# A change to a kernel

A Trainium2 kernel in Tile for eight cores. Each change is traced through the code before it is run; then its result is given, and at the end why.

## The inputs

From the reference program:

~~~python
kernel_name = 'mk_hybrid_d1_jaxref_r8_a8eea0'
~~~

The reference program's inputs, by name, type and shape, before any split over the cores:

~~~text
L0_attn_a_x: bfloat16 [1, 2048, 128]
L0_attn_a_Wq: bfloat16 [128, 128]
L0_attn_a_bq: bfloat16 [128]
L0_attn_a_Wk: bfloat16 [128, 8]
L0_attn_a_bk: bfloat16 [8]
L0_attn_a_Wv: bfloat16 [128, 8]
L0_attn_a_bv: bfloat16 [8]
L0_attn_a_Wo: bfloat16 [128, 128]
L0_attn_a_bo: bfloat16 [128]
L0_attn_b_W_toP: bfloat16 [128, 64]
L0_attn_b_W_U: bfloat16 [128, 64, 4]
L0_attn_b_W_F: bfloat16 [128, 64]
L0_attn_b_W_V: bfloat16 [64, 4]
L0_attn_b_W_lam: bfloat16 [64, 64]
L0_attn_b_B_mat: bfloat16 [64, 64]
L0_attn_b_C_mat: bfloat16 [64, 64]
L0_attn_b_W_fromP: bfloat16 [64, 128]
L0_ffn_sim_matrix: bfloat16 [128, 16]
L0_ffn_gates: bfloat16 [16]
L0_ffn_q_proj: bfloat16 [16, 128, 128]
L0_ffn_k_proj: bfloat16 [16, 128, 128]
L0_ffn_v_proj: bfloat16 [16, 128, 128]
L0_ffn_o_proj: bfloat16 [16, 128, 128]
~~~

## The kernel

This version passes the check below. Parts that the changes do not touch are left out, as marked.

~~~python
import numpy as np
import ml_dtypes
import concourse.bass as bass
import concourse.tile as tile
from concourse import mybir
from concourse.kernels.custom_comms.mesh import tile_mesh_allgather_device
F32 = mybir.dt.float32
F32R = mybir.dt.float32r
F16 = mybir.dt.float16
BF = mybir.dt.bfloat16
ALU = mybir.AluOpType
ACTF = mybir.ActivationFunctionType
AX = mybir.AxisListType
GROUPS = [list(range(8))]
T, D, NB = 2048, 128, 16
E = 16
def input_shard_spec():
    return {}
def _tables():
    bf = ml_dtypes.bfloat16
    half = 4
    theta = (10000.0 ** (-np.arange(half, dtype=np.float32) / half)).astype(np.float32)
# ... lines 23 to 36 left out
    tri64 = (k % 64 <= q).astype(np.float32)
# ... lines 38 to 44 left out
    return c(idf), c(csz), c(cb), c(mk.astype(bf))
def rev(ap):
    dims = [list(d) for d in ap.ap]
    st, n = dims[-1]
    dims[-1] = [-st, n]
    return bass.AP(ap.tensor, ap.offset + st * (n - 1), dims)
def bc(ap, shape):
    return ap.to_broadcast(list(shape))
def exact(tc, I, out, tabs):
    nc = tc.nc
    V, S, PE, SP = nc.vector, nc.scalar, nc.tensor, nc.sync
    cf_d, csz_d, mk_d = tabs
    from contextlib import ExitStack
    with ExitStack() as es:
        cp = es.enter_context(tc.sbuf_pool(name="x_const", bufs=1))
        wk = es.enter_context(tc.sbuf_pool(name="x_work", bufs=1))
        pp = es.enter_context(tc.psum_pool(name="x_ps", bufs=1))
        def load(src, shape, name, stage=True):
            t = cp.tile(list(shape), F32, name="x_" + name)
            if not stage:
                SP.dma_start(out=t[:], in_=src)
                return t
            b = wk.tile(list(shape), BF, name="xb_" + name, tag="xb", bufs=2)
            SP.dma_start(out=b[:], in_=src)
            V.tensor_copy(out=t[:], in_=b[:])
            return t
        X = load(I["attn_a_x"][0, :, :].rearrange("(b p) c -> p b c", p=128), (128, NB, 128), "x")
        idf = load(cf_d[:, :], (128, 128), "idf", False)
        cs = load(csz_d[:, 8:24, :], (128, NB, 8), "cs", False)
        ops = pp.tile([128, 2048], F32, name="x_big", tag="S")
        band = cp.tile([128, 31, 128], BF, name="x_band")
        tri = wk.tile([128, 128], BF, name="x_tri")
        trf = wk.tile([128, 128], F32, name="x_trf")
        SP.dma_start(out=tri[:], in_=mk_d[:, 0, 7, :])
        V.tensor_copy(out=trf[:], in_=tri[:])
# ... lines 80 to 82 left out
        V.tensor_scalar(out=band[:, 15, :], in0=ops[:, 0:128], scalar1=0.5, scalar2=-3.0e38, op0=ALU.is_lt, op1=ALU.mult)
        c = cp.tile([128, 4], F32, name="x_eps")
        V.memset(c[:, 0:1], 1e-5)
        V.memset(c[:, 1:2], 1e-12)
        ind = cp.tile([128, 16], F32, name="x_ind")
        V.tensor_reduce(out=ind[:], in_=idf[:].rearrange("p (h d) -> p h d", d=8), axis=AX.X, op=ALU.add)
        def sqrt_inv(o, v, bias, scale=1.0):
            S.activation(out=o, in_=v, func=ACTF.Ln, scale=scale, bias=bias)
            S.activation(out=o, in_=o, func=ACTF.Exp, scale=-0.5)
        def norm(b):
            xb = wk.tile([128, 128], F32, name="x_xb")
            V.tensor_copy(out=xb[:].unsqueeze(1), in_=X[:, bass.ds(b, 1), :])
            s6 = wk.tile([128, 6], F32, name="x_s6")
            mv = wk.tile([128, 2], F32, name="x_mv")
            V.bn_stats(out=s6[:], in_=xb[:])
            V.bn_aggr(out=mv[:], in_=s6[:])
            sqrt_inv(mv[:, 1:2], mv[:, 1:2], c[:, 0:1])
            xn = wk.tile([128, 128], F32, name="x_xn")
            V.tensor_scalar(out=xn[:], in0=xb[:], scalar1=mv[:, 0:1], scalar2=mv[:, 1:2], op0=ALU.subtract, op1=ALU.mult)
            return xb, xn, tr(xn[:], "x_xnT")
        def tr(src, name):
            t_ps = pp.tile([128, 512], F32, name="x_t", tag="T", bufs=2)
            PE.transpose(t_ps[:, 0:128], src, idf[:])
            t = wk.tile([128, 128], F32, name=name)
            V.tensor_copy(out=t[:], in_=t_ps[:, 0:128])
            return t
        def softmax_av(qT, KT, Vv, width, scale, b):
            for j in range(4):
                PE.matmul(ops[:, j * 512:(j + 1) * 512], lhsT=qT, rhs=KT[:, j * 512:(j + 1) * 512], start=True, stop=True)
            P = wk.tile([128, NB, 128], F32, name="x_P")
# ... lines 113 to 116 left out
            m = wk.tile([128, 2], F32, name="x_m")
            V.tensor_reduce(out=m[:, 0:1], in_=P2, axis=AX.X, op=ALU.max)
            V.tensor_scalar(out=m[:, 1:2], in0=m[:, 0:1], scalar1=-1.0, scalar2=None, op0=ALU.mult)
            l = wk.tile([128, 1], F32, name="x_l")
            S.activation(out=P2, in_=P2, func=ACTF.Exp, bias=m[:, 1:2], accum_out=l[:])
            V.reciprocal(out=l[:], in_=l[:])
            PT = wk.tile([128, NB, 128], F32, name="x_PT")
            for j in range(4):
                t_ps = pp.tile([128, 512], F32, name="x_t4", tag="T", bufs=2)
# ... lines 126 to 128 left out
            o_ps = pp.tile([128, 512], F32, name="x_o", tag="O")
            for j in range(NB):
                PE.matmul(o_ps[:, 0:width], lhsT=PT[:, j, :], rhs=Vv[:, j, :], start=(j == 0), stop=(j == NB - 1))
            o = wk.tile([128, 128], F32, name="x_ob")
            V.tensor_scalar(out=o[:, 0:width], in0=o_ps[:, 0:width], scalar1=l[:], scalar2=None, op0=ALU.mult)
            return o
        def mm(lhsT, rhs, n, rows=128):
            p = pp.tile([128, 512], F32, name="x_w", tag="W")
            PE.matmul(p[0:rows, 0:n], lhsT=lhsT, rhs=rhs, start=True, stop=True)
            return p[0:rows, 0:n]
        with ExitStack() as st:
            ap_ = st.enter_context(tc.sbuf_pool(name="x_att", bufs=1))
            Wb = ap_.tile([128, 272], BF, name="x_Wb")
            W = ap_.tile([128, 272], F32, name="x_W")
            bb = ap_.tile([128, 272], BF, name="x_bb")
            bi = ap_.tile([128, 272], F32, name="x_bi")
# ... lines 145 to 149 left out
            Qa = ap_.tile([128, NB, 128], F32, name="x_Qa")
            KTa = ap_.tile([128, 2048], F32, name="x_KTa")
            Va = ap_.tile([128, NB, 8], F32, name="x_Va")
            with tc.For_i(0, NB, 1) as b:
                _, _, xnT = norm(b)
                r = wk.tile([128, 18, 8], F32, name="x_r")
                V.tensor_tensor(out=r[:].rearrange("p a b -> p (a b)"), in0=mm(xnT[:], W[:, 0:144], 144), in1=bi[:, 0:144], op=ALU.add)
                rr = wk.tile([128, 2, 17, 4], F32, name="x_rr")
                cb_ = wk.tile([128, 1, 8], F32, name="x_cb")
# ... lines 159 to 165 left out
                k16 = wk.tile([128, 16, 8], F32, name="x_k16")
# ... lines 167 to 169 left out
            with tc.For_i(0, NB, 1) as b:
                qb = wk.tile([128, 128], F32, name="x_qb")
                V.tensor_copy(out=qb[:].unsqueeze(1), in_=Qa[:, bass.ds(b, 1), :])
                qT = tr(qb[:], "x_qT")
                ob = wk.tile([128, 128], F32, name="x_oa")
                with tc.For_i(0, 16, 1) as h:
                    qh = wk.tile([128, 128], F32, name="x_qh")
# ... lines 177 to 180 left out
                y = wk.tile([128, 128], F32, name="x_y")
                V.tensor_tensor(out=y[:], in0=mm(oT[:], W[:, 144:272], 128), in1=bi[:, 144:272], op=ALU.add)
                V.tensor_tensor(out=X[:, bass.ds(b, 1), :], in0=X[:, bass.ds(b, 1), :], in1=y[:].unsqueeze(1), op=ALU.add)
        def ffn():
            with ExitStack() as st:
                fp = st.enter_context(tc.sbuf_pool(name="x_ffn", bufs=1))
                Wf = {}
                for nm in "qkvo":
                    Wf[nm] = fp.tile([128, E, 128], F32, name="x_W" + nm)
                    b_ = wk.tile([128, E, 128], BF, name="xb_p", tag="xb", bufs=2)
                    SP.dma_start(out=b_[:], in_=I["ffn_%s_proj" % nm][:, :, :].rearrange("e c h -> c e h"))
                    V.tensor_copy(out=Wf[nm][:], in_=b_[:])
                simb = fp.tile([128, E], BF, name="x_simb")
                gb = fp.tile([128, E], BF, name="x_gb")
                SP.dma_start(out=simb[:], in_=I["ffn_sim_matrix"][:, :])
                SP.dma_start(out=gb[:], in_=bc(I["ffn_gates"][:].unsqueeze(0), (128, E)))
                simf = fp.tile([128, E], F32, name="x_simf")
                sq = fp.tile([128, E], F32, name="x_sq")
                sg = fp.tile([128, E], F32, name="x_sg")
                ones = fp.tile([128, 128], F32, name="x_ones")
# ... lines 201 to 208 left out
                QTf = fp.tile([128, 2048], F32, name="x_QTf")
                KTf = fp.tile([128, 2048], F32, name="x_KTf")
                Vf = fp.tile([128, NB, 128], F32, name="x_Vf")
                RWf = fp.tile([128, NB, E], F32, name="x_RWf")
                with tc.For_i(0, NB, 1) as b:
                    _, xn, xnT = norm(b)
                    xq = wk.tile([128, 128], F32, name="x_sqr")
                    ri = wk.tile([128, 4], F32, name="x_ri")
# ... lines 217 to 219 left out
                    lg = wk.tile([128, E], F32, name="x_lg")
                    V.scalar_tensor_tensor(out=lg[:], in0=mm(xnT[:], simf[:], E), scalar=ri[:, 0:1], in1=sg[:], op0=ALU.mult, op1=ALU.subtract)
                    m8 = wk.tile([128, 8], F32, name="x_m8")
# ... lines 223 to 226 left out
                    ex = wk.tile([128, E], F32, name="x_ex")
                    S.activation(out=ex[:], in_=lg[:], func=ACTF.Exp, bias=ri[:, 1:2])
                    tm = wk.tile([128, E], F32, name="x_tm")
# ... lines 230 to 232 left out
                    rw = wk.tile([128, E], F32, name="x_rw")
# ... lines 234 to 237 left out
                    acc = wk.tile([128, 3, 128], F32, name="x_acc")
                    V.memset(acc[:], 0.0)
                    for e in range(E):
                        p = pp.tile([128, 512], F32, name="x_p3", tag="W")
# ... lines 242 to 249 left out
                with tc.For_i(0, NB, 1) as b:
                    qT = wk.tile([128, 128], F32, name="x_qT2")
# ... lines 252 to 254 left out
                    rw = wk.tile([128, 1, E], F32, name="x_rw2")
                    V.tensor_copy(out=rw[:], in_=RWf[:, bass.ds(b, 1), :])
                    y = wk.tile([128, 128], F32, name="x_y2")
# ... lines 258 to 263 left out
        with ExitStack() as st:
            sp_ = st.enter_context(tc.sbuf_pool(name="x_ssm", bufs=1))
            def ld(src, shape, name):
                t = sp_.tile(list(shape), F32, name="x_" + name)
                b_ = wk.tile(list(shape), BF, name="xb_" + name, tag="xb", bufs=2)
                SP.dma_start(out=b_[:], in_=src)
                V.tensor_copy(out=t[:], in_=b_[:])
                return t
            Wt = ld(I["attn_b_W_toP"][:, :], (128, 64), "toP")
            WF = ld(I["attn_b_W_F"][:, :], (128, 64), "WF")
            U = ld(I["attn_b_W_U"][:, :, :].rearrange("d p a -> d (p a)"), (128, 256), "U")
# ... lines 275 to 280 left out
            us = sp_.tile([128, 64], F32, name="x_us")
            V.tensor_reduce(out=us[:], in_=U[:].rearrange("d (p a) -> d p a", a=4), axis=AX.X, op=ALU.add)
            V.tensor_tensor(out=Wt[:], in0=Wt[:], in1=us[:], op=ALU.add)
            car = sp_.tile([64, 1], F32, name="x_car")
            V.memset(car[:], 0.0)
            def sigm(src, name):
                g = wk.tile([64, 128], F32, name=name)
                V.tensor_scalar(out=g[:], in0=src, scalar1=-80.0, scalar2=None, op0=ALU.max)
                S.activation(out=g[:], in_=g[:], func=ACTF.Exp, scale=-1.0)
                V.tensor_scalar(out=g[:], in0=g[:], scalar1=1.0, scalar2=None, op0=ALU.add)
                V.reciprocal(out=g[:], in_=g[:])
                return g
            with tc.For_i(0, NB, 1) as b:
                xb, _, xnT = norm(b)
                t = wk.tile([64, 128], F32, name="x_tt")
# ... lines 296 to 298 left out
                s = wk.tile([64, 128], F32, name="x_s")
# ... lines 300 to 302 left out
                y = wk.tile([128, 128], F32, name="x_y3")
# ... lines 304 to 306 left out
        Xb = cp.tile([128, NB, 128], BF, name="x_Xb")
        V.tensor_copy(out=Xb[:], in_=X[:])
        SP.dma_start(out=out[0, :, :].rearrange("(b p) c -> p b c", p=128), in_=Xb[:])
def kernel(tc, ins, outs):
    nc = tc.nc
    V, S, G, PE, SP = nc.vector, nc.scalar, nc.gpsimd, nc.tensor, nc.sync
    out = outs[0]
    I = {k.replace("L0_", ""): v for k, v in ins.items()}
# ... lines 315 to 322 left out
    total = gpool.tile([1, 1], mybir.dt.int32, name="total")
    es = ExitStack()
    with es:
        cp = es.enter_context(tc.sbuf_pool(name="const", bufs=1))
        wk = es.enter_context(tc.sbuf_pool(name="work", bufs=2))
        one = es.enter_context(tc.sbuf_pool(name="one", bufs=1))
# ... lines 329 to 331 left out
        xo = cp.tile([128, 2, 128], BF, name="xo")
        x_sb = cp.tile([128, NB, 128], BF, name="x_sb")
        cb = cp.tile([128, 384], BF, name="cb")
        Wraw = cp.tile([128, 212], BF, name="Wraw")
        bia = cp.tile([128, 356], BF, name="bia")
        csz = cp.tile([128, 24, 8], F32, name="csz")
        identf_t = cp.tile([128, 128], F32, name="identf")
        S.preload_act_table_set("natural_log_exp_and_others")
        S.dma_start(out=cb[:], in_=cb_d[:, :])
        S.dma_start(out=Wraw[:, 20:148], in_=I["attn_a_Wq"][:, :])
        S.dma_start(out=Wraw[:, 0:8], in_=I["attn_a_Wk"][:, :])
# ... lines 343 to 349 left out
        sim = cp.tile([128, E], BF, name="sim")
        SP.dma_start(out=sim[:], in_=I["ffn_sim_matrix"][:, :])
        ET = mybir.EngineType
# ... lines 353 to 357 left out
        cenf = cp.tile([128, 128], F32, name="cenf")
        ident = cb[:, 0:128]
        cen = cb[:, 128:256]
        tri64 = cb[:, 256:384]
        Wo = cp.tile([128, 128], BF, name="Wo")
        WU = cp.tile([128, 64, 4], BF, name="WU")
        WV = cp.tile([128, 256], BF, name="WV")
        WtF = cp.tile([128, 128], BF, name="WtF")
        W64 = cp.tile([64, 64 + 64 + 64 + 128], BF, name="W64")
        hot = cp.tile([128, 16], F32, name="hot")
        lamB = cp.tile([128, 128], BF, name="lamB")
        G.memset(lamB[:], 0.0)
        mask = cp.tile([128, 2, 8, 128], BF, name="mask")
        Wp = {}
        for nm in ("q", "k", "v", "o"):
            Wp[nm] = cp.tile([128, E, 128], BF, name="Wp_" + nm)
        def warmer(pool, tag="warm"):
            w = pool.tile([128, 512], F32, name="warm", tag=tag)
            def run(n):
                for _ in range(n):
                    PE.matmul(w[:], lhsT=ident, rhs=x_sb[:, 0:4, :].rearrange("p a b -> p (a b)"), start=True, stop=True)
            return run
        eps = cp.tile([128, 4], F32, name="eps")
        ones_b = cp.tile([128, 128], BF, name="ones_b")
        ones_f = cp.tile([128, 128], F32, name="ones_f")
        QTOK = cp.tile([128, 16, 64], BF, name="QTOK")
        KZ = cp.tile([128, 25, 64], BF, name="KZ")
        VZ = cp.tile([128, 24, 34], F32R, name="VZ")
        KT = cp.tile([128, 9, 128], BF, name="KT")
        KT2 = cp.tile([128, 9, 128], BF, name="KT2")
        QT = cp.tile([128, 1024], BF, name="QT")
# ... lines 389 to 396 left out
        G.memset(VZ[:].bitcast(F32), 0.0)
        G.tensor_copy(out=VZ[:, 0:8, 16:17], in_=bc(ones_f[:, 0:1].unsqueeze(1), (128, 8, 1)))
        G.tensor_copy(out=VZ[:, 8:24, 33:34], in_=bc(ones_f[:, 0:1].unsqueeze(1), (128, 16, 1)))
        wq3 = Wraw[:, 20:148].rearrange("p (h d) -> p h d", d=8)
        psA = es.enter_context(ExitStack())
        pS = psA.enter_context(tc.psum_pool(name="pS", bufs=2))
        pO = psA.enter_context(tc.psum_pool(name="pO", bufs=1))
        xT = cp.tile([128, NB, 128], BF, name="xT")
        st = cp.tile([128, NB, 6], F32, name="st")
        Wc_ps = pS.tile([128, 1024], F32, name="Wc_ps", tag="S")
        Wc = cp.tile([128, 212], BF, name="Wc")
        Wl = cp.tile([128, 212], BF, name="Wl")
        Wcf = cp.tile([128, 212], F32, name="Wcf")
        for i in range(4):
            xT_ps = pO.tile([128, 1024], BF, name="xT_ps%d" % i, tag="o%d" % i)
            for j in range(4):
                PE.transpose(xT_ps[:, j * 128:(j + 1) * 128], x_sb[:, 4 * i + j, :], ident)
            if i == 2:
                S.copy(out=Wc[:], in_=Wc_ps[:, 0:212])
                S.copy(out=Wcf[:], in_=Wc_ps[:, 0:212])
                G.tensor_tensor(out=Wl[:], in0=Wcf[:], in1=Wc[:], op=ALU.subtract)
            S.copy(out=xT[:, 4 * i:4 * i + 4, :], in_=xT_ps[:, 0:512].rearrange("p (b c) -> p b c", c=128))
            if i == 1:
                pidP = nc.partition_id(engines=[ET.PE])
# ... lines 421 to 426 left out
        d1 = cp.tile([128, NB], F32, name="d1")
        d2 = cp.tile([128, NB], F32, name="d2")
        rz = cp.tile([128, 24], F32, name="rz")
        V.tensor_tensor(out=d1[:], in0=st[:, :, 1], in1=st[:, :, 4], op=ALU.subtract)
        V.tensor_tensor(out=d2[:], in0=st[:, :, 2], in1=st[:, :, 5], op=ALU.add)
        V.scalar_tensor_tensor(out=d1[:], in0=d1[:], scalar=32.0, in1=d1[:], op0=ALU.mult, op1=ALU.mult)
        V.tensor_tensor(out=d2[:], in0=d2[:], in1=d1[:], op=ALU.add)
        S.activation(out=d1[:], in_=d2[:], func=ACTF.Ln, scale=1.0 / 128.0, bias=eps[:, 0:1])
        S.activation(out=rz[:, 8:24], in_=d1[:], func=ACTF.Exp, scale=-0.5)
        S.activation(out=rz[:, 0:8], in_=rev(d1[:, 0:8]), func=ACTF.Exp, scale=-0.5)
        kv_ps = pS.tile([128, 1024], F32, name="kv_ps", tag="S")
        kv3 = kv_ps[:, 0:480].rearrange("p (b c) -> p b c", c=20)
        first = list(range(8, 20)) + list(range(8))
        for zs, W in ((first, Wc), (first, Wl), (range(20, 24), Wc), (range(20, 24), Wl)):
            for z in zs:
                b = 7 - z if z < 8 else z - 8
                PE.matmul(kv3[:, z, 0:20], lhsT=xT[:, b, :], rhs=W[:, 0:20], start=(z == 8 and W is Wc), stop=(W is Wl), skip_group_check=True)
        xTo = cp.tile([128, 2, 128], BF, name="xTo")
        for k in range(2):
            V.tensor_copy(out=xTo[:, k:k + 1, :], in_=xT[:, bass.ds(offs[k], 1), :])
        rso = cp.tile([128, 2], F32, name="rso")
        cso = cp.tile([128, 2, 8], F32, name="cso")
# ... lines 449 to 453 left out
        q_ps = pO.tile([128, 512], F32, name="q_ps", tag="o1")
        for k in range(2):
            PE.matmul(q_ps[:, k * 192:(k + 1) * 192], lhsT=xTo[:, k, :], rhs=Wc[:, 20:212], start=True, stop=False)
            PE.matmul(q_ps[:, k * 192:(k + 1) * 192], lhsT=xTo[:, k, :], rhs=Wl[:, 20:212], start=False, stop=True)
        for k in range(2):
            G.tensor_copy(out=cso[:, k:k + 1, :], in_=csz[:, bass.ds(offs[k] + 8, 1), :])
        simf = cp.tile([128, E], F32, name="simf")
        sim2 = cp.tile([128, E], F32, name="sim2")
        simn = cp.tile([128, E], F32, name="simn")
        simc = cp.tile([128, E], F32, name="simc")
        G.tensor_copy(out=simf[:], in_=sim[:])
        G.tensor_tensor(out=sim2[:], in0=simf[:], in1=simf[:], op=ALU.mult)
        for k in range(2):
            G.tensor_copy(out=rso[:, k:k + 1], in_=rz[:, bass.ds(offs[k] + 8, 1)])
        warm_up = warmer(pO, "o2")
        ss_ps = pO.tile([128, 512], F32, name="ss_ps", tag="o3")
        PE.matmul(ss_ps[:, 0:E], lhsT=ones_f[:], rhs=sim2[:], start=True, stop=True)
        warm_up(7)
        kv = cp.tile([128, 24, 12], F32, name="kv")
        vz = cp.tile([128, 24, 8], F32, name="vz")
        qn = cp.tile([128, 2, 192], F32, name="qn")
        qt = cp.tile([128, 2, 2, 16, 4], F32, name="qt")
        kr = cp.tile([128, 24, 2, 4], F32, name="kr")
        Vw = cp.tile([128, 17, 34], F32R, name="Vw")
        Vd = cp.tile([128, 2, 34], F32R, name="Vd")
        q0 = qn[:, :, 0:128].rearrange("p k (h d) -> p k h d", d=8)
        qr0 = qn[:, :, 128:192].rearrange("p k (h d) -> p k h d", d=4)
        def qsb(k):
            V.scalar_tensor_tensor(out=qn[:, k, :], in0=q_ps[:, k * 192:(k + 1) * 192], scalar=rso[:, k:k + 1], in1=bia[:, 20:212], op0=ALU.mult, op1=ALU.add)
        V.tensor_tensor(out=kv[:], in0=kv3[:, :, 0:12], in1=bc(rz[:].unsqueeze(2), (128, 24, 12)), op=ALU.mult)
        S.copy(out=vz[:], in_=kv3[:, :, 12:20])
        S.activation(out=sim2[:], in_=ss_ps[:, 0:E], func=ACTF.Ln, bias=eps[:, 1:2])
        S.activation(out=sim2[:], in_=sim2[:], func=ACTF.Exp, scale=-0.5)
        V.tensor_tensor(out=kv[:], in0=kv[:], in1=bc(bia[:, 0:12].unsqueeze(1), (128, 24, 12)), op=ALU.add)
        qsb(0)
        V.tensor_tensor(out=kr[:, :, 0, :], in0=kv[:, :, 0:4], in1=csz[:, :, 0:4], op=ALU.mult)
        V.tensor_tensor(out=kr[:, :, 1, :], in0=kv[:, :, 8:12], in1=csz[:, :, 4:8], op=ALU.mult)
        qsb(1)
        V.tensor_tensor(out=kv[:, :, 0:4], in0=kr[:, :, 0, :], in1=kr[:, :, 1, :], op=ALU.add)
        V.tensor_tensor(out=qt[:, 0], in0=q0[:, :, :, 0:4], in1=bc(cso[:, :, 0:4].unsqueeze(2), (128, 2, 16, 4)), op=ALU.mult)
        V.tensor_tensor(out=qt[:, 1], in0=qr0, in1=bc(cso[:, :, 4:8].unsqueeze(2), (128, 2, 16, 4)), op=ALU.mult)
        zr = ((0, 8, 0), (8, 24, 24))
        for a, b, c in zr:
            V.tensor_copy(out=KZ[:, a:b, c:c + 16].rearrange("p s (r d) -> p s r d", d=8),
                          in_=bc(kv[:, a:b, 0:8].unsqueeze(2), (128, b - a, 2, 8)))
        for a, b, c in zr:
            V.tensor_tensor(out=KZ[:, a:b, c + 16:c + 24], in0=kv[:, a:b, 0:8], in1=KZ[:, a:b, c:c + 8], op=ALU.subtract)
        V.tensor_tensor(out=q0[:, :, :, 0:4], in0=qt[:, 0], in1=qt[:, 1], op=ALU.add)
        for k in range(2):
            c = 24 * k
            V.tensor_copy(out=QTOK[:, :, c:c + 8], in_=q0[:, k])
            S.copy(out=QTOK[:, :, c + 16:c + 24], in_=q0[:, k])
        kx = cp.tile([64, 64], BF, name="kx")
        for k in range(2):
            c = 24 * k
            V.tensor_tensor(out=QTOK[:, :, c + 8:c + 16], in0=q0[:, k], in1=QTOK[:, :, c:c + 8], op=ALU.subtract)
        G.tensor_tensor(out=vz[:], in0=vz[:], in1=bc(rz[:].unsqueeze(2), (128, 24, 8)), op=ALU.mult)
        G.tensor_tensor(out=vz[:], in0=vz[:], in1=bc(bia[:, 12:20].unsqueeze(1), (128, 24, 8)), op=ALU.add)
        G.tensor_tensor(out=simn[:], in0=simf[:], in1=sim2[:], op=ALU.mult)
        G.tensor_scalar(out=cenf[:], in0=identf, scalar1=-1.0 / 128.0, scalar2=None, op0=ALU.add)
        for a, b, c in ((0, 8, 0), (8, 24, 17)):
            G.tensor_copy(out=VZ[:, a:b, c:c + 8], in_=vz[:, a:b, :])
            G.tensor_tensor(out=VZ[:, a:b, c + 8:c + 16], in0=vz[:, a:b, :], in1=VZ[:, a:b, c:c + 8].bitcast(F32), op=ALU.subtract)
        G.tensor_copy(out=Vw[:], in_=VZ[:, bass.ds(7 - pid, 17), :])
        for h in range(2):
            G.tensor_copy(out=Vd[0:64, h, :], in_=Vw[64 * h:64 * h + 64, 0, :])
            G.tensor_copy(out=Vd[64:128, h, :], in_=Vw[64 * h:64 * h + 64, 16, :])
        PE.matmul(ss_ps[:, 64:64 + E], lhsT=cenf[:], rhs=simn[:], start=True, stop=True)
        V.tensor_copy(out=simc[:], in_=ss_ps[:, 64:64 + E])
        kt_ps = [pS.tile([128, 1024], F32, name="kt_ps%d" % i, tag="S") for i in range(2)]
        kt3 = [t[:].bitcast(BF)[:, 0:640].rearrange("p (g c) -> p g c", c=128) for t in kt_ps]
        npid = pidP * (-1)
        for g in range(9):
            PE.transpose(kt3[0][:, g, :] if g < 4 else kt3[1][:, g - 4, :], KZ[:, bass.ds(npid + (7 + 2 * g), 2), :].rearrange("p a b -> p (a b)"), ident)
        S.copy(out=KT[:, 0:4, :], in_=kt3[0][:, 0:4, :])
        S.copy(out=KT[:, 4:9, :], in_=kt3[1][:, 0:5, :])
        QT3 = QT[:].rearrange("p (n c) -> p n c", c=128)
        for c in range(2):
            qt_ps = pO.tile([128, 1024], BF, name="qt_ps%d" % c, tag="o%d" % c)
            qt3 = qt_ps[:, 0:512].rearrange("p (g c) -> p g c", c=128)
            for j in range(4):
                h = 2 * (4 * c + j)
                PE.transpose(qt3[:, j, :], QTOK[:, h:h + 2, :].rearrange("p a b -> p (a b)"), ident)
            V.tensor_copy(out=QT3[:, 4 * c:4 * c + 4, :], in_=qt3[:, 0:4, :])
        kt2_ps = pO.tile([128, 1024], BF, name="kt2_ps", tag="o3")
        kt23 = kt2_ps[:].rearrange("p (g c) -> p g c", c=128)
        for g in range(1, 9):
            PE.transpose(kt23[:, g - 1, :], KZ[:, bass.ds(npid + (6 + 2 * g), 2), :].rearrange("p a b -> p (a b)"), ident)
        V.tensor_copy(out=kx[:], in_=KT[0:64, 0, 64:128])
        V.tensor_copy(out=KT[0:64, 0, 64:128], in_=KT[0:64, 8, 0:64])
        V.tensor_copy(out=KT[0:64, 8, 0:64], in_=kx[:])
        V.tensor_copy(out=KT[64:128, 8, :], in_=KT[0:64, 8, :])
        V.tensor_copy(out=KT2[:, 1:9, :], in_=kt23[:])
        V.tensor_copy(out=KT2[64:128, 8, :], in_=KT[0:64, 0, :])
        for nm, a, b in (("attn_a_bo", 212, 340), ("ffn_gates", 340, 356)):
            SP.dma_start(out=bia[:, a:b], in_=bc(I[nm][:].unsqueeze(0), (128, b - a)))
        SP.dma_start(out=WU[:], in_=I["attn_b_W_U"][:, :, :])
        SP.dma_start(out=WV[:], in_=bc(I["attn_b_W_V"][:, :].flatten().unsqueeze(0), (128, 256)))
        SP.dma_start(out=WtF[:, 0:64], in_=I["attn_b_W_toP"][:, :])
        SP.dma_start(out=WtF[:, 64:128], in_=I["attn_b_W_F"][:, :])
        for k in range(2):
            SP.dma_start(out=lamB[64 * k:64 * k + 64, 64 * k:64 * k + 64], in_=I["attn_b_W_lam"][:, :])
        for k in range(2):
            SP.dma_start(out=hot[64 * k:64 * k + 64, :], in_=bc(cf_d[bass.ds(offs[k], 1), 0:16], (64, 16)))
        SP.dma_start(out=W64[:, 64:128], in_=I["attn_b_B_mat"][:, :])
        SP.dma_start(out=W64[:, 128:192], in_=I["attn_b_C_mat"][:, :])
# ... lines 560 to 563 left out
        SP.dma_start(out=mask[:], in_=mk_d[:, :, bass.ds(7 - pid, 8), :])
        scA = float(1.0 / np.sqrt(np.float32(8.0)))
        O_t = [pO.tile([128, 512], F32, name="O%d" % c, tag="o%d" % c) for c in range(4)]
        units = [(0, g, c) for g in (1, 2, 0, 3, 4, 5, 6, 7) for c in range(2)] + [(0, 8, 0)] + [(1, g, c) for g in (8, 1, 2, 3, 4, 5, 6, 7) for c in range(2)]
        pend = []
        navs = [0] * 4
        def flush(n):
            while len(pend) > n:
                P, t, g, c = pend.pop(0)
                for i in range(2):
                    if (t, g) == (0, 8):
                        for cc in range(2):
                            navs[2 * i + cc] += 1
                            PE.matmul(O_t[2 * i + cc][0:34, :].rearrange("p (a b) -> p a b", b=128)[:, :, 64:128], lhsT=Vd[:, 1, :],
                                      rhs=P[:, i, :].rearrange("p (a b) -> p a b", b=64)[:, 4 * cc:4 * cc + 4, :],
                                      start=False, stop=navs[2 * i + cc] == 17, skip_group_check=True)
                        continue
                    cc, sl_ = 2 * i + c, 2 * g + i - t
                    navs[cc] += 1
                    PE.matmul(O_t[cc][0:34, :], lhsT=Vw[:, sl_, :] if sl_ % 16 else Vd[:, 0, :], rhs=P[:, i, :],
                              start=navs[cc] == 1, stop=navs[cc] == 17, skip_group_check=True)
        sg = cp.tile([128, E], F32, name="sg")
        Y = cp.tile([128, 64, 4], F32, name="Y")
        Weff = cp.tile([128, 64], F32, name="Weff")
        W64f = cp.tile([64, 320], F32, name="W64f")
        WuF = cp.tile([128, 128], F32, name="WuF")
        Wtf = cp.tile([128, 128], F32, name="Wtf")
        WCF = cp.tile([128, 128], F32, name="WCF")
        lamF = cp.tile([128, 128], F32, name="lamF")
        sel = cp.tile([128, 2, 64], F32, name="sel")
        WT = cp.tile([64, 192], F32, name="WT")
        Wof = cp.tile([128, 128], F32, name="Wof")
        xob = cp.tile([128, 2, 128], F32, name="xob")
        identh_t = cp.tile([128, 128], F16, name="identh")
        identh = identh_t[:]
        big = cp.tile([128, 2, 8], F32, name="big")
        G.memset(big[:], 3.0e38)
        rwT = cp.tile([128, 256], BF, name="rwT")
        G.memset(rwT[:], 0.0)
        zz = cp.tile([128, 128], F32, name="zz")
        G.memset(zz[:], 0.0)
        G.tensor_copy(out=sel[:], in_=bc(identf[:, 0:64].unsqueeze(1), (128, 2, 64)))
        for idx, (t, g, c) in enumerate(units):
            s_ps = pS.tile([128, 1024], F32, name="s_ps", tag="S")
            for i in range(2):
                rows = slice(64 * i, 64 * i + 64)
                PE.matmul(s_ps[:, 512 * i:512 * i + 512], lhsT=(KT2 if t else KT)[rows, g, :],
                          rhs=QT3[rows, 0:8, 64:128] if (t, g) == (0, 8) else QT[rows, c * 512:(c + 1) * 512], start=True, stop=True)
            P = wk.tile([128, 2, 512], F32R, name="P", bufs=6)
            S.activation(out=P[:].rearrange("p a b -> p (a b)"), in_=s_ps[:], func=ACTF.Exp, scale=scA)
            if g in (0, 8):
                w = 128 if (t, g) != (0, 8) else 64
                Pm = P[:, t:t + 1, :] if w == 128 else P[:]
                Pm = Pm.rearrange("p i (a b) -> p (i a) b", b=w)
                n = 4 if w == 128 else 16
                V.tensor_tensor(out=Pm, in0=Pm.bitcast(F32), in1=bc(tri64[:, 0:w].unsqueeze(1), (128, n, w)), op=ALU.mult)
            pend.append((P, t, g, c))
            flush(2)
            if idx == 12:
                S.activation(out=sg[:], in_=bia[:, 340:356], func=ACTF.Exp, scale=-1.0)
                V.tensor_scalar(out=sg[:], in0=sg[:], scalar1=1.0, scalar2=None, op0=ALU.add)
                V.reciprocal(out=sg[:], in_=sg[:])
# ... lines 626 to 631 left out
                V.tensor_copy(out=Wof[:], in_=Wo[:])
                V.tensor_tensor(out=xob[:], in0=xo[:], in1=bc(bia[:, 212:340].unsqueeze(1), (128, 2, 128)), op=ALU.add)
                V.tensor_copy(out=identh, in_=ident)
        flush(0)
        oS = cp.tile([34, 2048], F32, name="oS")
        for c in range(4):
            (S.copy if c % 2 else V.tensor_copy)(out=oS[:, c * 512:(c + 1) * 512], in_=O_t[c][0:34, :])
        LA = cp.tile([128, 34], F32, name="LA")
        lA = LA[:, 0:32].rearrange("p (h k) -> p h k", k=2)
        rl = cp.tile([128, 16, 2], F32, name="rl")
        oM = cp.tile([128, 16, 2, 8], F32, name="oM")
        oN = cp.tile([128, 2, 16, 8], F32, name="oN")
        oT = cp.tile([128, 256], F32, name="oT")
        oN5 = oN[:].rearrange("p k (g i) d -> p i g k d", i=2)
        for i in range(2):
            ot_ps = pS.tile([128, 1024], F32, name="ot_ps", tag="S")
            ot3 = ot_ps[:, 0:512].rearrange("p (h c) -> p h c", c=64)
            for g in range(8):
                PE.transpose(ot3[:, g, 0:34], oS[:, (8 * i + g) * 128:(8 * i + g + 1) * 128], identf[0:34, 0:34])
            ot4 = ot3[:, :, 0:34].rearrange("p h (k c) -> p h k c", k=2)
            hs = slice(8 * i, 8 * i + 8)
            V.reciprocal(out=rl[:, hs], in_=ot4[:, :, :, 16])
            V.tensor_reduce(out=oM[:, hs], in_=ot4[:, :, :, 0:16].rearrange("p h k (c d) -> p h k d c", c=2), axis=AX.X, op=ALU.add)
            V.tensor_tensor(out=oN5[:, i], in0=oM[:, hs], in1=bc(rl[:, hs].unsqueeze(3), (128, 8, 2, 8)), op=ALU.mult)
            S.copy(out=lA[:, hs], in_=ot4[:, :, :, 16])
        warm_up = warmer(pO, "o2")
        warm_up(4)
        for k in range(2):
            oT_ps = pO.tile([128, 512], F32, name="oT_ps%d" % k, tag="o%d" % k)
            PE.transpose(oT_ps[:, 0:128], oN[:, k].rearrange("p a b -> p (a b)"), identf)
            S.copy(out=oT[:, k * 128:(k + 1) * 128], in_=oT_ps[:, 0:128])
        warm_up(1)
        x1 = cp.tile([128, 2, 128], F32, name="x1")
        for k in range(2):
            pr_ps = pO.tile([128, 512], F32, name="pr_ps%d" % k, tag="o%d" % k)
# ... lines 667 to 671 left out
        ENG = {mybir.EngineType.DVE, mybir.EngineType.PE, mybir.EngineType.Activation}
        def stats(xin, l2):
            s6 = wk.tile([128, 2, 6], F32, name="s6")
            mv = wk.tile([128, 2, 2], F32, name="mv")
# ... lines 676 to 679 left out
            lnv = wk.tile([128, 2], F32, name="lnv")
            rs = wk.tile([128, 2], F32, name="rs")
            riv = None
            if l2:
                lnw = wk.tile([128, 2], F32, name="lnw")
                riv = wk.tile([128, 2], F32, name="riv")
                S.activation(out=lnw[:], in_=mv[:, :, 1], func=ACTF.Ln, scale=128.0, bias=eps[:, 2:3])
            S.activation(out=lnv[:], in_=mv[:, :, 1], func=ACTF.Ln, bias=eps[:, 0:1])
            if l2:
                S.activation(out=riv[:], in_=lnw[:], func=ACTF.Exp, scale=-0.5)
            S.activation(out=rs[:], in_=lnv[:], func=ACTF.Exp, scale=-0.5)
            return rs, riv, mv
        def ffn(xin, xout, L, M, li, after=None):
            st_ = ExitStack()
            with st_:
# ... lines 695 to 697 left out
                xrT = wk.tile([128, 256], F32, name="xrT")
                for k in range(2):
                    sl = slice(k * 128, (k + 1) * 128)
                    xr_ps = pp.tile([128, 512], F32, name="xr_ps%d" % k, tag="b%d" % k)
                    PE.transpose(xr_ps[:, 0:128], xin[:, k, :], identf)
                    S.copy(out=xrT[:, sl], in_=xr_ps[:, 0:128])
                warm_up(1)
                lg_ps = pp.tile([128, 512], F32, name="lg_ps", tag="b2")
                for k in range(2):
                    PE.matmul(lg_ps[:, k * 16:(k + 1) * 16], lhsT=xrT[:, k * 128:(k + 1) * 128], rhs=simc[:], start=True, stop=True)
                if li == 1:
                    wt_ps = pp.tile([128, 512], F32, name="wt_ps", tag="rb", bufs=4)
                    PE.transpose(wt_ps[0:64, 0:128], Weff[:], identf)
                    PE.transpose(wt_ps[0:64, 128:192], W64f[:, 128:192], identf[0:64, 0:64])
                warm_up(2 if li == 1 else 6)
                rs, riv, mv = stats(xin, True)
                if li == 1:
                    S.copy(out=WT[:], in_=wt_ps[0:64, 0:192])
                    wf_ps = pp.tile([128, 512], F32, name="wf_ps", tag="rb", bufs=4)
                    PE.matmul(wf_ps[:, 0:64], lhsT=WT[:, 0:128], rhs=W64f[:, 64:128], start=True, stop=True)
# ... lines 718 to 721 left out
                lg = wk.tile([128, 2, 16], F32, name="lg")
# ... lines 723 to 725 left out
                m8 = wk.tile([128, 2, 8], F32, name="m8")
                for k in range(2):
                    V.max(out=m8[:, k, :], in_=lg[:, k, :])
                npm = wk.tile([128, 2], F32, name="npm")
                V.tensor_scalar(out=npm[:], in0=m8[:, :, 0], scalar1=0.0, scalar2=-1.0, op0=ALU.max, op1=ALU.mult)
                V.tensor_copy(out=big[:, :, 0:2], in_=m8[:, :, 0:2])
                ex = wk.tile([128, 2, 16], F32, name="ex")
                for k in range(2):
                    S.activation(out=ex[:, k, :], in_=lg[:, k, :], func=ACTF.Exp, bias=npm[:, k:k + 1])
                if li == 1:
                    S.copy(out=WuF[:, 0:64], in_=wf_ps[:, 0:64])
                    S.copy(out=Wtf[:], in_=wf_ps[:, 64:192])
                    S.copy(out=WCF[:], in_=wf_ps[:, 192:320])
                ia = wk.tile([128, 2], F32, name="ia")
                V.tensor_scalar(out=ia[:], in0=m8[:, :, 0], scalar1=0.0, scalar2=None, op0=ALU.is_le)
                rep = wk.tile([128, 2, 16], F32, name="rep")
                for k in range(2):
                    V.match_replace(out=rep[:, k, :], in_to_replace=big[:, k, :], in_values=lg[:, k, :], imm_value=-3.0e38)
                tm = wk.tile([128, 2, 16], F32, name="tm")
                V.tensor_tensor(out=tm[:], in0=rep[:], in1=lg[:], op=ALU.not_equal)
                pe_ = wk.tile([128, 2, 16], F32, name="pe_")
                V.scalar_tensor_tensor(out=pe_[:], in0=lg[:], scalar=0.0, in1=ex[:], op0=ALU.is_gt, op1=ALU.mult)
                val = wk.tile([128, 2, 16], F32, name="val")
                sm = wk.tile([128, 2], F32, name="sm")
# ... lines 750 to 753 left out
                rw = wk.tile([128, 2, 16], BF, name="rw")
                V.tensor_tensor(out=rw[:], in0=val[:], in1=bc(sm[:].unsqueeze(2), (128, 2, 16)), op=ALU.mult)
                rt_ps = pp.tile([128, 1024], BF, name="rt_ps", tag="b0")
                for k in range(2):
                    PE.transpose(rt_ps[0:16, k * 128:(k + 1) * 128], rw[:, k, :], ident)
                V.tensor_copy(out=rwT[0:16, :], in_=rt_ps[0:16, 0:256])
                xn = wk.tile([128, 2, 128], F16, name="xn")
                xt_ps = pp.tile([128, 1024], F16, name="xt_ps", tag="b1")
                xtb = wk.tile([128, 256], F16, name="xtb")
                for k in range(2):
                    G.tensor_scalar(out=xn[:, k, :], in0=xin[:, k, :], scalar1=mv[:, k, 0:1], scalar2=rs[:, k:k + 1], op0=ALU.subtract, op1=ALU.mult)
                for k in range(2):
                    PE.transpose(xt_ps[:, k * 128:(k + 1) * 128], xn[:, k, :], identh)
                S.copy(out=xtb[:], in_=xt_ps[:, 0:256])
                RW = wk.tile([128, E, 256], F16, name="RW", bufs=1)
                xs = wk.tile([128, E, 256], F16, name="xs", bufs=1)
                k_ps = pp.tile([128, 512], F32, name="k_ps", tag="b2")
                v_ps = pp.tile([128, 512], F32, name="v_ps", tag="b0")
                q_ps = pp.tile([128, 512], F32, name="q_ps", tag="b1")
                kst = wk.tile([128, 256], F16, name="kst")
                vst = wk.tile([128, 2, 128], F16, name="vst")
                qst = wk.tile([128, 256], F16, name="qst")
                Kall = wk.tile([128, 8, 256], F16, name="Kall", bufs=1)
                Vall = wk.tile([128, 8, 2, 128], F16, name="Vall", bufs=1)
                rbs = {}
                def spread(g):
                    rb = pp.tile([128, 512], F32, name="rb", tag="rb", bufs=4)
                    for j in range(2):
                        PE.matmul(rb[:, j * 256:(j + 1) * 256], lhsT=bc(ident[:, 2 * g + j:2 * g + j + 1], (128, 128)), rhs=rwT[:],
                                  start=True, stop=True)
                    rbs[g] = rb[:].rearrange("p (a b) -> p a b", b=256)
                def keep(g):
                    S.copy(out=RW[:, 2 * g:2 * g + 2, :], in_=rbs[g])
                def scale(g, direct=False, eng=V):
                    gs = slice(2 * g, 2 * g + 2)
                    eng.tensor_tensor(out=xs[:, gs, :], in0=rbs[g] if direct else RW[:, gs, :],
                                      in1=bc(xtb[:].unsqueeze(1), (128, 2, 256)), op=ALU.mult)
                done = []
                def kproj(g):
                    for e in (2 * g, 2 * g + 1):
                        PE.matmul(k_ps[:, 0:256], lhsT=Wp["k"][:, e, :], rhs=xs[:, e, :], start=not done, stop=len(done) == 15)
                        done.append(e)
                for g in range(4):
                    spread(g)
                for g in range(3):
                    keep(g)
                scale(0)
                scale(1, eng=G)
                scale(3, True)
                scale(2)
                keep(3)
                for g in (4, 5, 6):
# ... lines 806 to 809 left out
                keep(5)
                scale(6, True)
                scale(7, True)
                scale(4)
                scale(5)
                for g in (3, 2, 1, 6, 7, 4, 5):
                    kproj(g)
                S.copy(out=kst[:], in_=k_ps[:, 0:256])
                tile_mesh_allgather_device(tc, Kall[:], kst[:], "R p f -> S p R f", replica_groups=GROUPS, stream="k")
                for e in range(E):
                    for k in range(2):
                        PE.matmul(v_ps[:, k * 128:(k + 1) * 128], lhsT=xs[:, e, k * 128:(k + 1) * 128], rhs=Wp["v"][:, e, :],
                                  start=(e == 0 and k == 0), stop=(e == E - 1), skip_group_check=True)
                V.tensor_copy(out=vst[:], in_=v_ps[:, 0:256].rearrange("p (a b) -> p a b", b=128))
                for g in (6, 7):
                    S.copy(out=RW[:, 2 * g:2 * g + 2, :], in_=rbs[g])
                tile_mesh_allgather_device(tc, Vall[:], vst[:], "R p b f -> S p R b f", replica_groups=GROUPS, stream="v")
                for e in range(E):
                    PE.matmul(q_ps[:, 0:256], lhsT=Wp["q"][:, e, :], rhs=xs[:, e, :], start=(e == 0), stop=(e == E - 1))
                S.copy(out=qst[:], in_=q_ps[:, 0:256])
            st_ = ExitStack()
            with st_:
                st_.enter_context(tc.manual_schedule(engines=ENG))
                pp = st_.enter_context(tc.psum_pool(name="ffa_ps%d" % li, bufs=1, reuse_waits="tile"))
                PA = wk.tile([128, 8, 256], BF, name="PA", bufs=1)
                PB = wk.tile([128, 8, 128], BF, name="PB", bufs=1)
                scF = float(1.0 / np.sqrt(128.0))
                o_ps = pp.tile([128, 512], F32, name="o_ps", tag="o")
                l_ps = pp.tile([128, 512], F32, name="l_ps", tag="l")
# ... lines 839 to 841 left out
                for g in range(4):
                    sa = pp.tile([128, 512], F32, name="sa", tag="sa%d" % g)
                    sa3 = sa[:].rearrange("p (a b) -> p a b", b=256)
                    for j in range(2):
                        R = 2 * g + j
                        PE.matmul(sa3[:, j, :], lhsT=Kall[:, R, 0:128], rhs=qst[:], start=(j == 0), stop=True, skip_group_check=True)
                    S.activation(out=PA[:, 2 * g:2 * g + 2, :], in_=sa3, func=ACTF.Exp, scale=scF)
                    V.tensor_tensor(out=PA[:, 2 * g:2 * g + 2, 0:128], in0=PA[:, 2 * g:2 * g + 2, 0:128], in1=mask[:, 0, 2 * g:2 * g + 2, :], op=ALU.mult)
                for g in range(2):
                    sb = pp.tile([128, 512], F32, name="sb", tag="sb%d" % g)
                    sb3 = sb[:].rearrange("p (a b) -> p a b", b=128)
                    for j in range(4):
                        R = 4 * g + j
# ... lines 855 to 859 left out
                aoT = wk.tile([128, 256], BF, name="aoT")
# ... lines 861 to 868 left out
                as_ = wk.tile([128, E, 256], BF, name="as_", bufs=1)
                y_ps = [pp.tile([128, 512], F32, name="y_ps%d" % k, tag="sa%d" % k) for k in range(2)]
                rlf = wk.tile([128, 2], F32, name="rlf")
# ... lines 872 to 885 left out
        x2 = cp.tile([128, 2, 128], F32, name="x2")
        L1 = LA[:, 32:34]
        L2 = cp.tile([128, 2], F32, name="L2")
        M1 = cp.tile([128, 3], F32, name="M1")
        M2 = cp.tile([128, 3], F32, name="M2")
        ffn(x1, x2, L1, M1, 1)
        num = cp.tile([128, 4], F32, name="num")
        def in_range(L, M, n, a):
            t = wk.tile([128, n], F32, name="rg%d" % a)
            V.tensor_scalar(out=t[:], in0=L, scalar1=2.0 ** -90, scalar2=None, op0=ALU.is_gt)
            V.scalar_tensor_tensor(out=t[:], in0=L, scalar=2.0 ** 90, in1=t[:], op0=ALU.is_lt, op1=ALU.mult, accum_out=num[:, a:a + 1])
            t2 = wk.tile([128, 3], F32, name="rm%d" % a)
            V.tensor_scalar(out=t2[:], in0=M, scalar1=6.0e4, scalar2=0.0, op0=ALU.is_lt, op1=ALU.add, accum_out=num[:, a + 1:a + 2])
        x3 = cp.tile([128, 2, 128], F32, name="x3")
        st_ = ExitStack()
        with st_:
# ... lines 902 to 904 left out
            xn = wk.tile([128, 2, 128], F32, name="xnb")
            warm_up = warmer(pp)
            warm_up(9)
            xt = wk.tile([128, 256], F32, name="xts")
            F_ps = pp.tile([128, 512], F32, name="F_ps", tag="F")
            u_ps = pp.tile([128, 512], F32, name="u_ps", tag="u")
            for k in range(2):
                sl = slice(k * 128, (k + 1) * 128)
                V.tensor_scalar(out=xn[:, k, :], in0=x2[:, k, :], scalar1=mv[:, k, 0:1], scalar2=rs[:, k:k + 1], op0=ALU.subtract, op1=ALU.mult)
                xt_ps = pp.tile([128, 512], F32, name="xts_ps%d" % k, tag="a%d" % k)
# ... lines 915 to 921 left out
            h_ps = [pp.tile([128, 512], F32, name="h_ps%d" % k, tag="h%d" % k) for k in range(2)]
            def sigm(out, z, nm_):
                t = wk.tile([128, 128], F32, name=nm_)
                S.activation(out=t[:], in_=z, func=ACTF.Exp, scale=-1.0)
                S.activation(out=t[:], in_=t[:], func=ACTF.Ln, bias=eps[:, 3:4])
                S.activation(out=out, in_=t[:], func=ACTF.Exp, scale=-1.0)
            Fg = wk.tile([128, 128], F32, name="Fg")
            sigm(Fg[:], F_ps[:, 0:128], "f1")
            z_ps = pp.tile([128, 512], F32, name="z_ps", tag="F")
# ... lines 931 to 934 left out
            lam = wk.tile([128, 128], F32, name="lam")
            sigm(lam[:], z_ps[:, 0:128], "f2")
            PS = wk.tile([128, 2, 128], F32, name="PS")
            ends = wk.tile([128, 2], F32, name="ends")
# ... lines 939 to 941 left out
            eall = wk.tile([128, 8, 2], F32, name="eall")
# ... lines 943 to 947 left out
            pz = wk.tile([128, 2, 16], F32, name="pz")
            V.memset(pz[0:64, :, 8:16], 0.0)
            car = wk.tile([128, 17], F32, name="car")
            V.memset(car[:, 0:1], 0.0)
            V.tensor_copy(out=pz[64:128, :, 8:16], in_=rev(eall[64:128].rearrange("p r a -> p a r")))
            e_ps = pp.tile([128, 512], F32, name="e_ps", tag="a0")
# ... lines 954 to 957 left out
            co = wk.tile([128, 1], F32, name="co")
            hot_ = wk.tile([128, 16], F32, name="hot_")
            V.scalar_tensor_tensor(out=hot_[:], in0=car[:, 0:16], scalar=1.0, in1=hot[:], op0=ALU.mult, op1=ALU.mult, accum_out=co[:])
            cb2 = wk.tile([128, 128], F32, name="cb2")
# ... lines 962 to 967 left out
        x4g = cp.tile([128, 258], BF, name="x4g")
        V.memset(x4g[:, 257:258], 0.0)
        x4 = x4g[:, 0:256].rearrange("p (k c) -> p k c", c=128)
        def finish_range():
            in_range(L2[:], M2[:], 2, 2)
            with nc.allow_low_precision("a count of at most 42"):
                V.tensor_reduce(out=x4g[:, 256:257], in_=num[:], axis=AX.X, op=ALU.add)
        ffn(x3, x4, L2[:], M2, 2, finish_range)
        fing = cp.tile([128, 8, 258], BF, name="fing")
# ... lines 977 to 985 left out
        S.dma_start(out=ov[:, 8:16, :], in_=hi)
        with tc.psum_pool(name="cnt_ps", bufs=1) as pp:
            c8 = cp.tile([128, 1], F32, name="c8")
            V.tensor_reduce(out=c8[:], in_=fing[:, :, 256], axis=AX.X, op=ALU.add)
            c_ps = pp.tile([1, 512], F32, name="c_ps")
# ... lines 991 to 997 left out
~~~

## The check

Each version is built for the chip and then run in the instruction-level simulator with its race detector on. The run must end, and the outputs must be finite and agree with the reference within bounds. A version can fail by a data race, a semaphore race, a deadlock, NaN or inf, wrong values, a read of memory that it has not written, or a refusal by the build. The simulator fills memory that was never written with NaN and refuses most reads of bytes that still belong to an earlier tile. Tile gives a tile its slot at its first write; tiles of one tag take their slots in the order in which the code first writes them, while other ready work may be reordered; a deadlock over slots is found when the kernel is built.

## Change 1, to the kernel above

~~~diff
--- before.py
+++ after.py
@@ -567,21 +567,23 @@
         units = [(0, g, c) for g in (1, 2, 0, 3, 4, 5, 6, 7) for c in range(2)] + [(0, 8, 0)] + [(1, g, c) for g in (8, 1, 2, 3, 4, 5, 6, 7) for c in range(2)]
         pend = []
         navs = [0] * 4
+        def av(ops):
+            for j in range(2):
+                for i, (cc, sel_, lhsT, rhs) in enumerate(ops):
+                    rows = slice(64 * (i ^ j), 64 * (i ^ j) + 64)
+                    navs[cc] += 1
+                    o = O_t[cc][0:34, :]
+                    if sel_:
+                        o = o.rearrange("p (a b) -> p a b", b=128)[:, :, 64:128]
+                    PE.matmul(o, lhsT=lhsT[rows], rhs=rhs[rows], start=navs[cc] == 1, stop=navs[cc] == 34, skip_group_check=True)
         def flush(n):
             while len(pend) > n:
                 P, t, g, c = pend.pop(0)
-                for i in range(2):
-                    if (t, g) == (0, 8):
-                        for cc in range(2):
-                            navs[2 * i + cc] += 1
-                            PE.matmul(O_t[2 * i + cc][0:34, :].rearrange("p (a b) -> p a b", b=128)[:, :, 64:128], lhsT=Vd[:, 1, :],
-                                      rhs=P[:, i, :].rearrange("p (a b) -> p a b", b=64)[:, 4 * cc:4 * cc + 4, :],
-                                      start=False, stop=navs[2 * i + cc] == 17, skip_group_check=True)
-                        continue
-                    cc, sl_ = 2 * i + c, 2 * g + i - t
-                    navs[cc] += 1
-                    PE.matmul(O_t[cc][0:34, :], lhsT=Vw[:, sl_, :] if sl_ % 16 else Vd[:, 0, :], rhs=P[:, i, :],
-                              start=navs[cc] == 1, stop=navs[cc] == 17, skip_group_check=True)
+                if (t, g) == (0, 8):
+                    for cc in range(2):
+                        av([(2 * i + cc, True, Vd[:, 1, :], P[:, i, :].rearrange("p (a b) -> p a b", b=64)[:, 4 * cc:4 * cc + 4, :]) for i in range(2)])
+                    continue
+                av([(2 * i + c, False, Vw[:, 2 * g + i - t, :] if (2 * g + i - t) % 16 else Vd[:, 0, :], P[:, i, :]) for i in range(2)])
         sg = cp.tile([128, E], F32, name="sg")
         Y = cp.tile([128, 64, 4], F32, name="Y")
         Weff = cp.tile([128, 64], F32, name="Weff")
~~~

### Trace

**Step 1. The hunk, line by line.** There is one hunk, and it sits in the attention AV stage.
- `av(ops)` is new. It loops `j` over 2 and `i` over 2, picks `rows = slice(64 * (i ^ j), 64 * (i ^ j) + 64)`, bumps `navs[cc]`, and issues `PE.matmul` on `lhsT[rows]`, `rhs[rows]` into `O_t[cc][0:34, :]`.
- `stop` moves from `navs == 17` to `navs == 34`, and `start` is `navs[cc] == 1` everywhere.
- `flush` now builds two-entry lists and calls `av`. The (0, 8) case calls it once per `cc`.
- Touched: `O_t[0..3]` (tags o0 to o3, fp32 [128, 512], one 2 KiB bank each), `P`, `Vw` and `Vd` as reads. No tile, tag or written SBUF byte is added.

**Step 2. Do the counts reach 34?** The units are `(0, g, c)` for eight g and two c, one `(0, 8, 0)`, then `(1, g, c)` for eight g and two c. Bank `cc = 2 * i + c` is visited by eight units at t=0 and eight at t=1. The (0, 8) unit visits all four banks through `for cc in range(2)` and `i`. That is 8 + 1 + 8 = 17 visits per bank, which agrees with the old constant. Each visit now makes two matmuls, one per `j`, so 34. The last unit, (1, 7, 1), brings banks 1 and 3 to 34, and (1, 7, 0) does so for banks 0 and 2. The stop flag falls on the true last matmul.

**Step 3. Does each product still cover all 128 partitions?** For i=0, j=0 gives rows 0:64 and j=1 gives 64:128. For i=1, j=0 gives 64:128 and j=1 gives 0:64. Each `lhsT`, `rhs` pair is therefore contracted over both halves, once each. The `lhsT` choice is the old test, `(2 * g + i - t) % 16`. For (0, 0) and i=0 the index is 0, so `Vd[:, 0, :]`; for (0, 1) and i=0 it is 2, so `Vw[:, 2, :]`; for (1, 8) and i=1 it is 16, so `Vd[:, 0, :]`. The sum is algebraically the same, apart from fp32 rounding order.

**Step 4. Shapes and operands.** `Vw[:, sl, :]` is [128, 34], so `lhsT[rows]` is [64, 34]. `P[:, i, :]` is [128, 512], so `rhs[rows]` is [64, 512]. In the (0, 8) case the rearranged rhs is [128, 4, 64], sliced to [64, 4, 64], and the output is [34, 4, 64]. Both operands start at the same partition, 0 or 64, which are legal tile rows. `P`, `Vw` and `Vd` are F32R in SBUF as before, and `Vd[0:64]` and `Vd[64:128]` are both written for each h. No unwritten byte is read.

**Step 5. Does the accumulate flag survive?** The first unit popped is (0, 1, 0). Its j=0 matmul on bank 0 has `navs == 1`, so `start=True`. With M=34, the clear covers two quadrants of that bank. The j=1 matmul has `start=False`, finds the bits set, and should add. The first visit to banks 1 and 3 is (0, 1, 1). The (0, 8) unit comes far later, so its strided output never carries `start=True`. In terms of flags the group is sound, provided the two writes do not overlap in time.

**Step 6. Which row tile writes which bank, in order?** A first trip, (0, 1, 0), issues:
1. rows 0:64 into bank o0
2. rows 64:128 into bank o2
3. rows 64:128 into bank o0
4. rows 0:64 into bank o2

A middle trip, (0, 8), issues the same pattern with cc=0, then (0:64, o1), (64:128, o3), (64:128, o1), (0:64, o3). The last trip, (1, 7, 1), is again rows 0:64 to o1, 64:128 to o3, 64:128 to o1, 0:64 to o3.

So matmuls 1 and 3 are different row tiles writing one bank and the same partitions 0 to 33. Matmuls 2 and 4 are such a pair too. Before the change every AV matmul had K=128 and used all rows, so no such pair existed here.

**Step 7. Is that pair ordered by anything?** The Trainium skill's PSUM page says that different row tiles cannot access the same PSUM bank at the same time, that the ISA cannot restrict it, and that software must synchronise. It reports `PSUM_COLLISION` at 4 or more fp32 columns, and these writes have 512 or 256. In the changed code the four matmuls follow each other on the PE queue with no wait between them. Two TensorE instructions get only queue order, and that is not enough across row tiles. No line puts a semaphore between 1 and 3.

**Step 8. Does the `i ^ j` interleave supply the order?** The intent appears to be that 3 queues behind 2 on rows 64:128. Matmuls 1 and 2 use disjoint rows and run together. The TensorE page gives starts and ends in program order, and packed tiles starting about 4 ns apart. That fixes issue order and the order of ends, but does not say that the write stream of 1 has left the bank before 3 begins writing. Matmul 3 shares no row with 1; its row-sharing predecessor is 2, which writes another bank. Likewise 4 shares rows with 1 and 3 shares rows with 2, so neither chain reaches the earlier write of the same bank. The interleave narrows the window without supplying a completion edge.

**Step 9. The score matmuls, for comparison.** In the units loop, `rows = slice(64 * i, 64 * i + 64)` also makes two row tiles. They write `s_ps[:, 512 * i:512 * i + 512]`, which is 2 KiB each, so two different banks. That form meets the rule and the new form does not.

**Step 10. Other hazards.** `flush(2)` and `flush(0)` are unchanged, so `P` with six buffers is released after its last matmul as before. The copy into `oS` still comes after `flush(0)`. No slot cycle and no space growth arise. Whether F32R at K=64 has some further limit, the Trainium skill does not say.

**Step 11. Weighing.** Counts, coverage, shapes and flags hold. One fault stands: every visit puts two row tiles into one PSUM bank with queue order only, from the first AV unit on. The forecast is an unordered PSUM bank access reported by the race detector. What remains in doubt is whether the detector accepts the interleave as separation.

Verdict before the run: it fails with a data race (chance of passing: 24 in 100).

### Result

The version failed with a data race.

~~~text
concourse.bass_interp.WorkerRaceCondition: Worker process crashed during simulation: 1 (exit code 1), 2 (exit code 1), 3 (exit code 1), 4 (exit code 1), 5 (exit code 1), 6 (exit code 1), 7 (exit code 1), 8 (exit code 1)
Worker 1 raised bass_rust.PsumBankConflict: PSUM bank conflict (core 0): PE WRITE(O0_435) and the earlier PE WRITE(O0_435) both use PSUM bank 4, partitions 0-31, and nothing orders them: the earlier instruction is PE instruction #227 and engine PE is only synchronized with PE instructions through #218. PSUM collision: two Tensor Engine matmuls from different row tiles (stationary operands at SBUF partitions 0 and 64, tiling mode 64x128) write the same PSUM bank quadrant (partitions 0-33 and 0-33) without ordering. The PE array runs different row tiles of one tiling mode concurrently; on trn2 t [cut]
Prior Instruction I-474 :  PE Matmult wait:S[Pool_88]>=24 out=[dt.float32@O0_435_set:[[512, 34], [1, 512]]] in=[dt.float32r@P_462_set:[[1024, 64], [1, 512]], dt.float32r@Vw_335_set+68:[[578, 64], [1, 34]]] start_tensor_calc=True stop_tensor_calc=False tile_size=(64, 64) tile_position=(0, 0)  layer=timed_kernel
Current Instruction I-476 :  PE Matmult out=[dt.float32@O0_435_set:[[512, 34], [1, 512]]] in=[dt.float32r@P_462_set+65536:[[1024, 64], [1, 512]], dt.float32r@Vw_335_set+37060:[[578, 64], [1, 34]]] start_tensor_calc=False stop_tensor_calc=False tile_size=(64, 64) tile_position=(64, 0)  layer=timed_kernel
Prior Instruction Traceback:
File "kernel.py", line 623, in kernel
flush(2)
File "kernel.py", line 586, in flush
av([(2 * i + c, False, Vw[:, 2 * g + i - t, :] if (2 * g + i - t) % 16 else Vd[:, 0, :], P[:, i, :]) for i in range(2)])
File "kernel.py", line 578, in av
PE.matmul(o, lhsT=lhsT[rows], rhs=rhs[rows], start=navs[cc] == 1, stop=navs[cc] == 34, skip_grou
~~~

## Trying a fix

Step 7 already found this fault. PE #227 (I-474, stationary partition 0) and I-476 (partition 64) both write O0_435, bank 4, partitions 0-33, while PE is synchronized only through #218. A completion edge is needed at each row-tile switch in one bank; all eight banks are taken. The message is cut.

~~~diff
--- before.py
+++ after.py
@@ -568,13 +568,27 @@
         pend = []
         navs = [0] * 4
-        def av(ops):
-            for j in range(2):
-                for i, (cc, sel_, lhsT, rhs) in enumerate(ops):
-                    rows = slice(64 * (i ^ j), 64 * (i ^ j) + 64)
-                    navs[cc] += 1
-                    o = O_t[cc][0:34, :]
-                    if sel_:
-                        o = o.rearrange("p (a b) -> p a b", b=128)[:, :, 64:128]
-                    PE.matmul(o, lhsT=lhsT[rows], rhs=rhs[rows], start=navs[cc] == 1, stop=navs[cc] == 34, skip_group_check=True)
+        pol = [0, 0]
+        late = []
+        avp = cp.tile([34, 4], F32, name="avp")
+        def half(c, ops):
+            for i, (cc, sel_, lhsT, rhs) in enumerate(ops):
+                h = i ^ pol[c]
+                rows = slice(64 * h, 64 * h + 64)
+                navs[cc] += 1
+                o = O_t[cc][0:34, :]
+                if sel_:
+                    o = o.rearrange("p (a b) -> p a b", b=128)[:, :, 64:128]
+                PE.matmul(o, lhsT=lhsT[rows], rhs=rhs[rows], start=navs[cc] == 1, stop=True, skip_group_check=True)
+        def second():
+            while late:
+                half(*late.pop(0))
+        def av(c, ops):
+            half(c, ops)
+            for op in ops:
+                cc = op[0]
+                V.tensor_copy(out=avp[:, cc:cc + 1], in_=O_t[cc][0:34, 64:65])
+            pol[c] ^= 1
+            second()
+            late.append((c, ops))
         def flush(n):
             while len(pend) > n:
@@ -582,7 +596,7 @@
                 if (t, g) == (0, 8):
                     for cc in range(2):
-                        av([(2 * i + cc, True, Vd[:, 1, :], P[:, i, :].rearrange("p (a b) -> p a b", b=64)[:, 4 * cc:4 * cc + 4, :]) for i in range(2)])
+                        av(cc, [(2 * i + cc, True, Vd[:, 1, :], P[:, i, :].rearrange("p (a b) -> p a b", b=64)[:, 4 * cc:4 * cc + 4, :]) for i in range(2)])
                     continue
-                av([(2 * i + c, False, Vw[:, 2 * g + i - t, :] if (2 * g + i - t) % 16 else Vd[:, 0, :], P[:, i, :]) for i in range(2)])
+                av(c, [(2 * i + c, False, Vw[:, 2 * g + i - t, :] if (2 * g + i - t) % 16 else Vd[:, 0, :], P[:, i, :]) for i in range(2)])
         sg = cp.tile([128, E], F32, name="sg")
         Y = cp.tile([128, 64, 4], F32, name="Y")
@@ -636,4 +650,5 @@
                 V.tensor_copy(out=identh, in_=ident)
         flush(0)
+        second()
         oS = cp.tile([34, 2048], F32, name="oS")
         for c in range(4):
~~~

Each bank changes row tile once per visit, and a Vector read of column 64 then stands between: it waits for the first half, and the second half waits for it. Consecutive visits share a row tile. One more P stays live, four of six buffers, and avp holds 16 bytes a partition. The risk is the read of a partial sum and accumulation after stop=True. The order itself looks firm. Chance of passing: 80 in 100.

The patched version passed the check.

The run confirms that the patched version passes, so the partial-sum reads and accumulation after `stop=True` were accepted; it was not run on a chip. The patch cures the fault. It gives up issuing both halves of a visit together and adds 68 small Vector reads.

## Why change 1 failed

The deciding rule is in the message and on the Trainium skill's PSUM page: TensorE runs different row tiles of one tiling mode concurrently, so two of them may not write one bank quadrant without ordering, and queue order is not enough. Before the change each AV matmul used all 128 rows, so no pair of different row tiles met in an accumulator bank.

The hazard is a real one on the chip: the skill page measured error 1004 for writes from different row tiles into one bank quadrant at 4 or more fp32 columns, and these have 512 or 256. Not run here on a chip.

The trace in hindsight. The forecast was right, and by the real cause. Steps 6 and 7 decided it, and both hold. Step 11's doubt whether the detector accepts the interleave as separation is settled as step 8 reasoned: the message says that nothing orders the pair. Step 10's F32R question at K=64 is answered as far as the check goes: the build made both instructions with `tile_size=(64, 64)`, and the patched version, which keeps F32R operands at K=64, passed. The counts of step 2 stand in the patched version too, 17 visits and 34 matmuls per bank, though `stop` no longer depends on them.

To carry over. When a matmul's contraction is split into row slices at different start partitions, check that no two row tiles of one tiling mode write one PSUM bank quadrant unless a real wait or an explicit drain separates the writes; order on the TensorE queue does not. A PSUM bank of its own for each row tile also meets the rule, where banks are free.
